# A change to a kernel

A Trainium2 kernel in Tile for eight cores. Each change is traced through the code before it is run; then its result is given, and at the end why.

## The inputs

The reference program's inputs, by name, type and shape, before any split over the cores:

~~~text
x: bfloat16 [16, 128, 512]
ctx_512: bfloat16 [16, 128, 128]
L0_ffn_gate_weight: bfloat16 [32, 512]
L0_ffn_e_bias: bfloat16 [32]
L0_ffn_w1: bfloat16 [32, 256, 512]
L0_ffn_w2: bfloat16 [32, 512, 256]
L0_ffn_w3: bfloat16 [32, 256, 512]
L0_ffn_shared_w1: bfloat16 [256, 512]
L0_ffn_shared_w2: bfloat16 [512, 256]
L0_ffn_shared_w3: bfloat16 [256, 512]
~~~

## The kernel

This version passes the check below. Parts that the changes do not touch are left out, as marked.

~~~python
import concourse.bass as bass
from concourse import mybir
FH = mybir.dt.float16
BF = mybir.dt.bfloat16
F32 = mybir.dt.float32
I32 = mybir.dt.int32
ALU = mybir.AluOpType
ACT = mybir.ActivationFunctionType
AX = mybir.AxisListType
CORES = ("core_a", "core_b", "hbm")
GROUPS = [list(range(8))]
D = 512
NE = 4
NT = 4
NF = 5
NS = NT * 128
# ... lines 17 to 27 left out
def kernel(tc, ins, outs):
# ... lines 29 to 31 left out
    xg = nc.dram_tensor("xg", [NPAD, D], BF)
    part = nc.dram_tensor("part", [NPAD, D], BF)
    with (
        tc.sbuf_pool(name="cst", bufs=1) as cst,
        tc.sbuf_pool(name="wts", bufs=1) as wts,
        tc.sbuf_pool(name="wk", bufs=2) as wk,
        tc.psum_pool(name="ps", bufs=1) as ps,
    ):
        def ps_s(shape, name, dt=F32):
            return ps.tile(shape, dt, name=name, tag="s", bufs=2)
        def ps_tp(shape, name, dt=BF):
            return ps.tile(shape, dt, name=name, tag="tp", bufs=2)
        def ps_av(shape, name, dt=F32):
            return ps.tile(shape, dt, name=name, tag="av", bufs=2)
        xs = cst.tile([128, 2, D], BF, name="xs")
        cx = cst.tile([128, 2, 128], BF, name="cx")
        nc.sync.dma_start(out=xs[:, 0, :], in_=x[0, :, :])
        nc.scalar.dma_start(out=cx[:], in_=ctxt[:, :, :].rearrange("b t f -> t b f"))
        nc.sync.dma_start(out=xs[:, 1, :], in_=x[1, :, :])
        gwn = cst.tile([32, D], BF, name="gwn")
        nc.scalar.dma_start(out=gwn[:], in_=ins["L0_ffn_gate_weight"][:, :])
        ebb = cst.tile([128, 32], BF, name="ebb")
        nc.scalar.dma_start(out=ebb[:], in_=ins["L0_ffn_e_bias"][:].unsqueeze(0).to_broadcast([128, 32]))
        NW = NE + 1
# ... lines 56 to 59 left out
        for e in [NE, 0, 1, 2, 3]:
            if e < NE:
                s1, s3, s2 = ins["L0_ffn_w1"][e], ins["L0_ffn_w3"][e], ins["L0_ffn_w2"][e]
            else:
                s1, s3, s2 = ins["L0_ffn_shared_w1"][:, :], ins["L0_ffn_shared_w3"][:, :], ins["L0_ffn_shared_w2"][:, :]
            nc.sync.dma_start(out=w1n[e], in_=s1.rearrange("(m p) d -> p m d", p=128))
# ... lines 66 to 72 stand in the diff
        cm = cst.tile([128, 2, 2, 8, 2, 2, 16], BF, name="cm")
        vx = cst.tile([128, 2, 8, 17], BF, name="vx")
        nc.vector.memzero(cm[:, 0])
        nc.vector.memzero(cm[:, 1])
        nc.vector.memset(vx[:, :, :, 16:17], 1.0)
        def copy_keys(b):
            for j in range(2):
                nc.gpsimd.tensor_copy(cm[:, b, j, :, :, j, :], cx[:, b, :].rearrange("p (k d) -> p k d", k=8).unsqueeze(2).to_broadcast([128, 8, 2, 16]))
        h1 = cst.tile([128, 2, D], F32, name="h1")
        q = cst.tile([128, 2, D], BF, name="q")
        qT = cst.tile([128, 2, 4, 128], BF, name="qT")
        kbd = cst.tile([128, 2, 4, 2, 128], BF, name="kbd")
        def stats(src, tag):
# ... lines 86 to 90 left out
            nc.vector.tensor_scalar(out=ve[:], in0=mv[:, 1:2], scalar1=EPS, scalar2=None, op0=ALU.add)
# ... lines 92 to 95 left out
        w1T = [wT[:, e, 0].rearrange("p (c i) -> p c i", c=4) for e in range(NW)]
        w3T = [wT[:, e, 1].rearrange("p (c i) -> p c i", c=4) for e in range(NW)]
        w2T = [wT[:, e, 2].rearrange("p (k d) -> p k d", k=2) for e in range(NW)]
        def w_unit(e, i, eng):
            tile, cols = (ps_tp([128, 1024], "wtp"), 0) if eng == "v" else (ps_s([128, 1024], "wts", BF), 0)
            tp = tile[:]
            for a in range(8):
# ... lines 103 to 106 left out
                nc.tensor.transpose(tp[:, 128 * a:128 * a + 128], src, ident[:])
            if eng == "v":
                nc.vector.tensor_copy(wT[:, e, i], tp)
            else:
                nc.scalar.activation(wT[:, e, i], tp, ACT.Copy)
        wunits = [(e, i) for e in [NE, 0, 1, 2, 3] for i in range(3)]
        def scores(b, cc, gp):
            sp = ps_s([128, 2, 2, 2, 128], "sp")
            for c2 in range(2):
                for j in range(2):
                    for gi in range(2):
                        rows = slice(64 * gp + 32 * gi, 64 * gp + 32 * gi + 32)
# ... lines 119 to 122 left out
        def keysT(b):
            ktp = ps_tp([128, 4, 2, 128], "ktp")
            for c in range(4):
                for j in range(2):
                    nc.tensor.transpose(ktp[:, c, j, :], cm[:, b, j, 2 * c:2 * c + 2].rearrange("p k r j d -> p (k r j d)"), ident[:])
            nc.vector.tensor_copy(kbd[:, b, 0:2], ktp[:, 0:2])
            nc.scalar.activation(kbd[:, b, 2:4], ktp[:, 2:4], ACT.Copy)
        def queriesT(b):
            qtp = ps_tp([128, 4, 128], "qtp")
            for c in range(4):
                nc.tensor.transpose(qtp[:, c, :], q[:, b, 128 * c:128 * c + 128], ident[:])
            nc.vector.tensor_copy(qT[:, b], qtp[:])
        def make_q(b, mv, r):
            rq = wk.tile([128, 1], F32, name="rq")
            nc.vector.tensor_scalar(out=rq[:], in0=r[:], scalar1=0.25, scalar2=None, op0=ALU.mult)
            nc.vector.tensor_scalar(out=q[:, b, :], in0=xs[:, b, :], scalar1=mv[:, 0:1], scalar2=rq[:], op0=ALU.subtract, op1=ALU.mult)
        def normalise(b, pT, v=None, bs=None):
            if v is None:
                v, bs = vx[:, b], slice(b, b + 1)
            for hf in range(2):
                av = ps_av([128, 16, 17], "av")
# ... lines 144 to 150 left out
                nc.vector.tensor_tensor(at[:, 0].rearrange("p (h d) -> p h d", d=16), av[:, :, 0:16], rc[:].unsqueeze(2).to_broadcast([128, 16, 16]), ALU.mult)
                cols = slice(256 * hf, 256 * hf + 256)
                nc.vector.tensor_tensor(h1[:, bs, cols], at[:], xs[:, bs, cols], ALU.add)
        ET = mybir.EngineType
# ... lines 155 to 161 stand in the diff
            copy_keys(1)
# ... lines 163 to 180 stand in the diff
            gwT = cst.tile([128, 4, 32], BF, name="gwT")
# ... lines 182 to 226 stand in the diff
                qTf = wk.tile([128, 4, 128], BF, name="qTf", bufs=1)
                kf = wk.tile([128, 4, 2, 128], BF, name="kf", bufs=1)
                vf = wk.tile([128, 8, 17], BF, name="vf", bufs=1)
                nc.vector.tensor_copy(qTf[:], qT[:, bass.ds(bi, 1)].rearrange("p b c t -> p (b c) t"))
# ... lines 231 to 233 left out
                for g in range(4):
# ... lines 235 to 237 left out
                    nc.vector.tensor_reduce(m[:, :, g, :], sp[:], axis=AX.X, op=ALU.max)
                mn = wk.tile([128, 4, 32], BF, name="mn")
                nc.vector.tensor_scalar(out=mn[:], in0=m[:].rearrange("p c g j -> p (c g j)").unsqueeze(1).to_broadcast([128, 4, 32]), scalar1=-1.0, scalar2=None, op0=ALU.mult)
                mtp = ps_tp([128, 128], "mtp")
                nc.tensor.transpose(mtp[:], mn[:].rearrange("p a h -> p (a h)"), ident[:])
# ... lines 243 to 245 left out
                for cc in range(2):
                    for gp in range(2):
                        sp = ps_s([128, 2, 2, 2, 128], "sp")
                        for gi in range(2):
                            g = 2 * gp + gi
                            rows = slice(32 * g, 32 * g + 32)
                            for c2 in range(2):
                                c = 2 * cc + c2
                                for j in range(2):
                                    h = 8 * c + 2 * g + j
                                    nc.tensor.matmul(sp[:, gi, c2, j, :], lhsT=kf[rows, c, j, :], rhs=qTf[rows, c, :], start=True, stop=False)
                                    nc.tensor.matmul(sp[:, gi, c2, j, :], lhsT=sel32[rows, h:h + 1].to_broadcast([32, 128]), rhs=mT[rows, :], start=False, stop=True)
# ... lines 258 to 261 left out
        xrow = [cst.tile([128, D], BF, name=f"xrow{b}") for b in range(2)]
        xnT = cst.tile([128, 4, 2, 128], BF, name="xnT")
        identh = cst.tile([128, 128], FH, name="identh")
        nc.gpsimd.tensor_copy(identh[:], ident[:])
# ... lines 266 to 275 left out
        dump = cst.tile([128, NF], F32, name="dump")
# ... lines 277 to 282 left out
        emask = cst.tile([128, 4], F32, name="emask")
# ... lines 284 to 292 left out
        basec = cst.tile([128, 4], FH, name="basec")
        nc.gpsimd.tensor_tensor(basec[:], bc_f[:], emask[:], ALU.mult)
        tc_i = cst.tile([128, 2], I32, name="tc_i")
# ... lines 296 to 305 left out
        nc.gpsimd.tensor_tensor(tcol2[:], tc_f[:], half2[:], ALU.mult)
        basea = cst.tile([128, 1], FH, name="basea")
        own = cst.tile([128, 4], F32, name="own")
        nc.gpsimd.tensor_tensor(own[:], basec[:], emask[:], ALU.mult)
        for e in range(1, 4):
            nc.gpsimd.tensor_tensor(own[:, 0:1], own[:, 0:1], own[:, e:e + 1], ALU.add)
        nc.gpsimd.tensor_copy(basea[:], own[:, 0:1])
        NK = 12
        ci = cst.tile([128, NK], I32, name="ci")
# ... lines 315 to 317 left out
        ci2 = cst.tile([128, NF], I32, name="ci2")
# ... lines 319 to 323 left out
        zrow = cst.tile([128, 2, D], BF, name="zrow")
# ... lines 325 to 327 left out
        for k in range(NF):
            rs = slice(NTOK + 128 * k, NTOK + 128 * k + 128)
            nc.sync.dma_start(out=part[rs, :], in_=zrow[:, 0, :])
            nc.sync.dma_start(out=xg[rs, :], in_=zrow[:, 0, :])
        with (
            tc.collective(replica_groups=GROUPS, shared_outs=[cme[:], xg[0:NTOK, :]], sems=3) as cc,
            tc.manual_schedule(engines={ET.PE, ET.Activation, ET.DVE}),
# ... lines 335 to 340 stand in the diff
                mv, r = sB[b]
                xn = wk.tile([128, D], F32, name="xn")
                mr_ = wk.tile([128, 1], F32, name="mr_")
# ... lines 344 to 377 stand in the diff
            sf = wk.tile([128, 2, 8, 4], F32, name="sf")
            nc.vector.tensor_tensor(sf[:].rearrange("p b g k -> p b (g k)"), sc[:], ebb[:].unsqueeze(1).to_broadcast([128, 2, 32]), ALU.add)
            hi = wk.tile([128, 2, 8, 2], F32, name="hi")
            lo = wk.tile([128, 2, 8, 2], F32, name="lo")
# ... lines 382 to 391 left out
            nc.vector.tensor_tensor(gs[:], t1[:], t2[:], ALU.add)
# ... lines 393 to 395 left out
            nc.vector.tensor_copy(v8[:, :, 4:8], v8[:, :, 0:1].to_broadcast([128, 2, 4]))
# ... lines 397 to 400 left out
            nc.vector.scalar_tensor_tensor(out=ms[:].rearrange("p b g k -> p (b g) k"), in0=gr[:].rearrange("p b g -> p (b g)").unsqueeze(2).to_broadcast([128, 16, 4]), scalar=-2.9e38, in1=sf[:].rearrange("p b g k -> p (b g) k"), op0=ALU.is_lt, op1=ALU.mult)
# ... lines 402 to 409 left out
            for b in range(2):
                nc.vector.scalar_tensor_tensor(out=cw[:, b], in0=mr[:, b], scalar=-2.9e38, in1=sc[:, b], op0=ALU.is_lt, op1=ALU.mult, accum_out=sw[:, b:b + 1])
            nc.vector.tensor_scalar(out=sw[:], in0=sw[:], scalar1=1e-20, scalar2=0.4, op0=ALU.add, op1=ALU.mult)
            nc.vector.reciprocal(sw[:], sw[:])
            cwn = wk.tile([128, 2, 32], FH, name="cwn")
            nc.vector.tensor_tensor(cwn[:], cw[:], sw[:].unsqueeze(2).to_broadcast([128, 2, 32]), ALU.mult)
            ctp = ps_tp([32, 2, 128], "ctp", FH)
# ... lines 417 to 422 stand in the diff
                cc.wait_inc(sems[b], incs[b], acquire=[xgv[:, b]])
        BC = lambda t, shape: t.to_broadcast(shape)
        mk = cst.tile([128, 64], F32, name="mk")
        cs = cst.tile([128, 64], F32, name="cs")
        mka = cst.tile([128, 2, 64], F32, name="mka")
        am = amask[:].unsqueeze(2).to_broadcast([128, 2, 64])
        off = cst.tile([128, 2], F32, name="off")
        oA = cst.tile([128, NS], FH, name="oA")
        oB = cst.tile([128, NS], FH, name="oB")
        vbd = cst.tile([128, 2, 64], FH, name="vbd")
        wbd = cst.tile([128, 2, 64], FH, name="wbd")
        bp2 = cst.tile([128, NT, 4], F32, name="bp2")
        idx = cst.tile([128, NT, NE], I32, name="idx")
        wv = cst.tile([128, NT, NE], F32, name="wv")
        nb = cst.tile([128, NE], F32, name="nb")
        ohs = [cst.tile([128, NS], FH, name=f"oh{pr}") for pr in range(2)]
        nc.gpsimd.tensor_tensor(wbd[:], cme[:].unsqueeze(1).to_broadcast([128, 2, 64]), am, ALU.mult)
        with tc.manual_schedule(engines={ET.PE, ET.Activation, ET.DVE}):
# ... lines 441 to 455 stand in the diff
                rw = slice(64 * pr, 64 * pr + 64)
                gp = ps_s([128, 2, 512], "gp")
# ... lines 458 to 468 stand in the diff
                ip = ps_av([128, NT, 2], "ip")
# ... lines 470 to 478 stand in the diff
                nc.tensor.matmul(gps[pr][:, 1, :], lhsT=wbd[rw].rearrange("p a t -> p (a t)"), rhs=o[rw], start=st, stop=not st)
            ow = wk.tile([128, NS], FH, name="ow")
            nc.vector.tensor_tensor(ow[:], gps[pr][:, 1, :], ohs[pr][:], ALU.mult)
            wvp = ps_av([128, NT, 2], "wvp")
            for j in range(NT):
                nc.tensor.matmul(wvp[:, j, :], lhsT=ow[:, 128 * j:128 * j + 128], rhs=ones2[:], start=True, stop=True)
            nc.vector.tensor_copy(wv[:, :, 2 * pr:2 * pr + 2], wvp[:])
        V = nc.vector
        S3 = [128, NE, NF]
        kx = cst.tile([128, NE, NK], F32, name="kx")
        X = cst.tile([128, NE], F32, name="X")
        Xc = cst.tile([128, NE], F32, name="Xc")
        Y = cst.tile([128, NE], F32, name="Y")
# ... lines 492 to 496 left out
        thA = cst.tile([128, NF], F32, name="thA")
        thB = cst.tile([128, NF], F32, name="thB")
        flx = cst.tile([128, NF + 1 + NE], F32, name="flx")
# ... lines 500 to 505 stand in the diff
            V.tensor_tensor(Y[:], Xc[:], X[:], ALU.subtract)
            fb = fio[:].unsqueeze(1).to_broadcast(S3)
            V.tensor_tensor(c1[:], Y[:].unsqueeze(2).to_broadcast(S3), fb, ALU.is_le)
            V.tensor_tensor(sel[:], Xc[:].unsqueeze(2).to_broadcast(S3), fb, ALU.is_gt)
            V.tensor_tensor(sel[:], sel[:], c1[:], ALU.mult)
            V.scalar_tensor_tensor(out=bs3[:], in0=Y[:].unsqueeze(2).to_broadcast(S3), scalar=-128.0, in1=thr[:, 0:NF].unsqueeze(1).to_broadcast(S3), op0=ALU.mult, op1=ALU.add)
            V.tensor_tensor(bs3[:], bs3[:], sel[:], ALU.mult)
            V.tensor_reduce(basef[:], bs3[:].rearrange("p e f -> p f e"), axis=AX.X, op=ALU.add)
            V.tensor_tensor(c1[:], sel[:], emask[:].unsqueeze(2).to_broadcast(S3), ALU.mult)
            V.tensor_reduce(selp[:], c1[:].rearrange("p e f -> p f e"), axis=AX.X, op=ALU.add)
            V.tensor_scalar(out=selp[:], in0=selp[:], scalar1=-8192.0, scalar2=8192.0, op0=ALU.mult, op1=ALU.add)
            V.tensor_tensor(selp[:], selp[:], basef[:], ALU.subtract)
            V.tensor_scalar(out=thA[:], in0=selp[:], scalar1=off[:, 0:1], scalar2=None, op0=ALU.add)
            V.tensor_scalar(out=thB[:], in0=selp[:], scalar1=off[:, 1:2], scalar2=None, op0=ALU.add)
            V.tensor_tensor(c1[:], sel[:], fio[:, 0:NE].unsqueeze(2).to_broadcast(S3), ALU.mult)
            V.tensor_reduce(flx[:, 0:NF], c1[:].rearrange("p e f -> p f e"), axis=AX.X, op=ALU.add)
            V.tensor_scalar(out=sb0[:], in0=Y[:], scalar1=float(NF), scalar2=None, op0=ALU.max)
            V.tensor_tensor(flx[:, NF + 1:], Xc[:], sb0[:], ALU.subtract)
            V.tensor_scalar(out=flx[:, NF + 1:], in0=flx[:, NF + 1:], scalar1=0.0, scalar2=None, op0=ALU.max)
            V.tensor_reduce(flx[:, NF:NF + 1], flx[:, NF + 1:], axis=AX.X, op=ALU.max)
            V.tensor_copy(flxi[:], flx[:])
            V.tensor_tensor(sb0[:], sb0[:], Y[:], ALU.subtract)
            V.tensor_scalar(out=sb0[:], in0=sb0[:], scalar1=128.0, scalar2=float(NS), op0=ALU.mult, op1=ALU.add)
# ... lines 529 to 534 left out
        fidx = cst.tile([128, NF], I32, name="fidx")
        fwv = cst.tile([128, NF], F32, name="fwv")
        fbp = cst.tile([128, NF], F32, name="fbp")
        def further_lists():
            SF = [128, NF, 128]
            ib = iota1[:, 0:128].unsqueeze(1).to_broadcast(SF)
            V.tensor_tensor(fA[:], ib, thA[:].unsqueeze(2).to_broadcast(SF), ALU.is_gt)
            V.tensor_tensor(fB[:], ib, thB[:].unsqueeze(2).to_broadcast(SF), ALU.is_gt)
            V.tensor_tensor(fA[:], fA[:], fB[:], ALU.subtract)
            V.tensor_tensor(iotab[:], iota1[0:64, 0:128].unsqueeze(1).to_broadcast([64, NF, 128]), basef[0:64, :].unsqueeze(2).to_broadcast([64, NF, 128]), ALU.add)
            V.tensor_tensor(v1[:], vbd[:, 0], vbd[:, 1], ALU.add)
            for l, dst, oth, op in ((v1, fo, iotab, ALU.is_equal), (cme, fw, fo, ALU.mult)):
                gp = ps_s([64, 2, 512], "fgp")
                for h, (f0, f1) in enumerate(((0, 4), (4, NF))):
                    n = 128 * (f1 - f0)
                    nc.tensor.matmul(gp[:, h, 0:n], lhsT=l[:], rhs=fA[:, f0:f1].rearrange("p f s -> p (f s)"), start=True, stop=True)
                    V.tensor_tensor(dst[:, f0:f1].rearrange("p f s -> p (f s)"), gp[:, h, 0:n], oth[:, f0:f1].rearrange("p f s -> p (f s)"), op)
            bp = ps_av([128, NF], "fbpp")
            for f in range(NF):
                nc.tensor.matmul(bp[:, f:f + 1], lhsT=fA[:, f], rhs=basea[:], start=True, stop=True)
            V.scalar_tensor_tensor(out=fbp[:], in0=bp[:], scalar=8192.0, in1=dump[:], op0=ALU.add, op1=ALU.min)
            ip = ps_av([128, 2, NF], "fip")
            for f in range(NF):
                nc.tensor.matmul(ip[:, 0, f:f + 1], lhsT=fo[:, f], rhs=tcol2[0:64, 0:1], start=True, stop=True)
                nc.tensor.matmul(ip[:, 1, f:f + 1], lhsT=fw[:, f], rhs=ones2[0:64, 0:1], start=True, stop=True)
            V.tensor_tensor(fidx[:], ip[:, 0], fbp[:], ALU.add)
            V.tensor_copy(fwv[:], ip[:, 1])
        res = h1
        aS = cst.tile([128, 2, 256], BF, name="aS")
        def shared_up():
            for mm in range(2):
                gu = ps_s([128, 2, 512], "gus")
                for i, w in enumerate((w1T, w3T)):
                    for c in range(4):
                        nc.tensor.matmul(gu[:, i, 0:256], lhsT=w[NE][:, c, 128 * mm:128 * mm + 128], rhs=xnT[:, c].rearrange("p b t -> p (b t)"), start=(c == 0), stop=(c == 3))
                sg = wk.tile([128, 512], F32, name="sg")
                nc.scalar.activation(sg[:, 0:256], gu[:, 0, 0:256], ACT.Silu)
                nc.vector.tensor_tensor(aS[:, mm, :], sg[:, 0:256], gu[:, 1, 0:256], ALU.mult)
        def shared_down():
            for b in range(2):
                yp = ps_av([128, D], "yp")
                for k in range(2):
# ... lines 577 to 592 stand in the diff
            for mm in range(2):
                gu = ps_s([128, 2, 512], "gu")
                for i, w in enumerate((w1, w3)):
                    for c in range(4):
                        nc.tensor.matmul(gu[:, i, 0:n], lhsT=w[:, c, 128 * mm:128 * mm + 128], rhs=xT[:, c, 0:n], start=(c == 0), stop=(c == 3))
# ... lines 598 to 609 stand in the diff
                    nc.scalar.activation(ys[:], yp[:], ACT.Copy, scale=wvs[j])
                sct = nc.gpsimd.indirect_dma_start(out=part[:, :], out_offset=bass.IndirectOffsetOnAxis(ap=idxs[j], axis=0), in_=ys[:], in_offset=None, compute_op=ALU.add)
                for o in cur:
                    tc.declare_no_dep(sct.ins, o.ins, reason="slots of one expert are distinct tokens")
# ... lines 614 to 626 stand in the diff
                nc.sync.dma_start(out=natw[:, 3 * f:3 * f + 3], in_=wT[:, bass.ds(ef, 1)].rearrange("p e u f -> p (e u) f"))
# ... lines 628 to 648 stand in the diff
            for e in range(NE):
                rw = slice(64 * (e // 2), 64 * (e // 2) + 64)
                a = e % 2
                extra = nc.values_load(flxi[0:1, NF + 1 + e:NF + 2 + e], min_val=0, max_val=16)
                nc.vector.tensor_copy(sb[:], sb0[:, e:e + 1])
                with tc.For_i(0, extra, 1):
                    iot = wk.tile([128, 128], F32, name="iot")
                    nc.vector.tensor_scalar(out=iot[:], in0=iota1[:, 0:128], scalar1=sb[:], scalar2=None, op0=ALU.add)
                    nc.vector.tensor_scalar(out=sb[:], in0=sb[:], scalar1=128.0, scalar2=None, op0=ALU.add)
                    xA = wk.tile([128, 128], FH, name="xA")
                    nc.vector.tensor_scalar(out=xA[:], in0=iot[:], scalar1=off[:, 0:1], scalar2=None, op0=ALU.is_gt)
                    xB = wk.tile([128, 128], FH, name="xB")
                    nc.vector.tensor_scalar(out=xB[:], in0=iot[:], scalar1=off[:, 1:2], scalar2=-1.0, op0=ALU.is_gt, op1=ALU.mult)
                    bp = ps_av([128, 1], "bpo")
                    nc.tensor.matmul(bp[:], lhsT=xA[:], rhs=basec[:, e:e + 1], start=True, stop=False)
                    nc.tensor.matmul(bp[:], lhsT=xB[:], rhs=basec[:, e:e + 1], start=False, stop=True)
                    bpo = wk.tile([128, 1], F32, name="bpo2")
                    nc.vector.scalar_tensor_tensor(out=bpo[:], in0=bp[:], scalar=8192.0, in1=dump[:, 0:1], op0=ALU.add, op1=ALU.min)
                    gp = ps_s([128, 2, 512], "gpo")
                    for i, l in enumerate((vbd, wbd)):
# ... lines 669 to 673 left out
                    nc.vector.tensor_tensor(owo[:], gp[:, 1, 0:128], oho[:], ALU.mult)
                    ipo = ps_av([128, 2], "ipo")
                    nc.tensor.matmul(ipo[:, 0:1], lhsT=oho[:], rhs=tcol2[:, a:a + 1], start=True, stop=True)
                    nc.tensor.matmul(ipo[:, 1:2], lhsT=owo[:], rhs=ones2[:, a:a + 1], start=True, stop=True)
                    idxo = wk.tile([128, 1], I32, name="idxo")
                    nc.vector.tensor_tensor(idxo[:], ipo[:, 0:1], bpo[:], ALU.add)
                    wvo = wk.tile([128, 1], F32, name="wvo")
                    nc.vector.tensor_copy(wvo[:], ipo[:, 1:2])
                    xr = wk.tile([128, D], BF, name="xr", bufs=8)
                    nc.gpsimd.indirect_dma_start(out=xr[:], out_offset=None, in_=xg[:, :], in_offset=bass.IndirectOffsetOnAxis(ap=idxo[:], axis=0))
                    tp = ps_tp([128, 4, 128], "gtp2")
                    for c in range(4):
                        nc.tensor.transpose(tp[:, c, :], xr[:, 128 * c:128 * c + 128], ident[:])
                    xTo = wk.tile([128, 4, 128], BF, name="xTo")
                    nc.vector.tensor_copy(xTo[:], tp[:])
                    aTo = wk.tile([128, 2, 128], BF, name="aTo")
                    for mm in range(2):
                        gu = ps_s([128, 2, 512], "gu")
                        for i, wT in enumerate((w1T, w3T)):
                            for c in range(4):
                                nc.tensor.matmul(gu[:, i, 0:128], lhsT=wT[e][:, c, 128 * mm:128 * mm + 128], rhs=xTo[:, c], start=(c == 0), stop=(c == 3))
                        sg = wk.tile([128, 512], F32, name="sg")
                        nc.scalar.activation(sg[:, 0:128], gu[:, 0, 0:128], ACT.Silu)
                        nc.vector.tensor_tensor(aTo[:, mm], sg[:, 0:128], gu[:, 1, 0:128], ALU.mult)
# ... lines 698 to 704 stand in the diff
                        tc.add_manual_dep(sct.ins, o.ins.name, SYNC, reason="same rows may be accumulated by the last expert")
        a2 = [natw[:, 4 * b:4 * b + 4].rearrange("p u (r d) -> p (u r) d", r=2) for b in range(2)]
        fa = [cst.tile([128, 8, D], BF, name=f"fa_{b}") for b in range(2)]
        with tc.collective(replica_groups=GROUPS, shared_outs=a2 + [t[:] for t in fa], sems=4) as cc:
            sems = cc.sems
            incs = []
            for b in range(2):
                incs.append(cc.remote_dma_broadcast_einops(a2[b], partv[:, b], remote_sem=sems[b], rearrange="R S p f -> S p R f"))
# ... lines 713 to 718 stand in the diff
                for rr in range(8):
                    nc.tensor.matmul(yp[:], lhsT=ident[:], rhs=a2[b][:, rr, :], start=(rr == 0), stop=(rr == 7))
                nc.vector.tensor_tensor(fin[:], yp[:], res[:, b, :], ALU.add)
                incs.append(cc.remote_dma_broadcast_einops(fa[b][:], fin[:], remote_sem=sems[2 + b], repeat="R p f -> S p R f"))
# ... lines 723 to 726 left out
~~~

## The check

Each version is built for the chip and then run in the instruction-level simulator with its race detector on. The run must end, and the outputs must be finite and agree with the reference within bounds. A version can fail by a data race, a semaphore race, a deadlock, NaN or inf, wrong values, a read of memory that it has not written, or a refusal by the build. The simulator fills memory that was never written with NaN and refuses most reads of bytes that still belong to an earlier tile. Tile gives a tile its slot at its first write; tiles of one tag take their slots in the order in which the code first writes them, while other ready work may be reordered; a deadlock over slots is found when the kernel is built.

## Change 1, to the kernel above

~~~diff
--- before.py
+++ after.py
@@ -66,7 +66,7 @@
             nc.sync.dma_start(out=w3n[e], in_=s3.rearrange("(m p) d -> p m d", p=128))
             nc.sync.dma_start(out=w2n[e], in_=s2.rearrange("(c p) i -> p c i", p=128))
         ident = cst.tile([128, 128], BF, name="ident")
-        nc.gpsimd.memset(ident[:], 1.0)
+        nc.vector.memset(ident[:], 1.0)
         nc.gpsimd.affine_select(ident[:], ident[:], pattern=[[-1, 128]], compare_op=ALU.is_equal, fill=0.0, base=0, channel_multiplier=1)
         mhalf = cst.tile([128, 2], F32, name="mhalf")
         nc.gpsimd.memset(mhalf[:], -0.5)
@@ -155,7 +155,26 @@
         def take(n, eng):
             for _ in range(n):
                 w_unit(*wunits.pop(0), eng)
+        sel32 = cst.tile([128, 32], BF, name="sel32")
+        eye2 = cst.tile([2, 2], F32, name="eye2")
+        mx = cst.tile([128, 2], F32, name="mx")
+        ksq = cst.tile([128, 2, 128], F32, name="ksq")
+        qsq = [cst.tile([128, D], BF, name=f"qsq{b}") for b in range(2)]
+        qn = cst.tile([128, 64], F32, name="qn")
+        kn = cst.tile([128, 16], F32, name="kn")
+        mxb = cst.tile([128, 2], BF, name="mxb")
+        mr2 = cst.tile([2, 1], F32, name="mr2")
+        mqs = cst.tile([1, 2], F32, name="mqs")
+        safe = cst.tile([1, 1], F32, name="safe")
+        unsafe = cst.tile([1, 1], I32, name="unsafe")
+        zw = cst.tile([128, D], BF, name="zw")
+        nc.vector.memset(zw[:], 0.0)
+        def warm(n, dm):
+            for _ in range(n):
+                nc.tensor.matmul(dm[:], lhsT=zw[:, 0:128], rhs=zw[:], start=True, stop=True)
         with tc.manual_schedule(engines={ET.PE, ET.Activation, ET.DVE, ET.Pool}):
+            dm = ps_av([128, D], "dm")
+            warm(5, dm)
             copy_keys(0)
             s0 = stats(xs[:, 0, :], "l1")
             s1 = stats(xs[:, 1, :], "l1")
@@ -163,18 +182,25 @@
             for b in range(2):
                 nc.gpsimd.tensor_copy(vx[:, b, :, 0:16], cx[:, b, :].rearrange("p (k d) -> p k d", k=8))
             keysT(0)
+            warm(2, dm)
             make_q(0, *s0)
             queriesT(0)
-            take(1, "a")
             make_q(1, *s1)
             pA = {}
             pA[0, 0, 0] = scores(0, 0, 0)
             pA[0, 0, 1] = scores(0, 0, 1)
             keysT(1)
             queriesT(1)
+            nc.gpsimd.tensor_tensor(ksq[:], cx[:], cx[:], ALU.mult)
+            for b in range(2):
+                nc.gpsimd.tensor_tensor(qsq[b][:], q[:, b], q[:, b], ALU.mult)
+            nc.gpsimd.tensor_copy(eye2[:], ident[0:2, 0:2])
             pA[0, 1, 0] = scores(0, 1, 0)
             take(1, "v")
+            nc.vector.tensor_reduce(kn[:], ksq[:].rearrange("p b (k d) -> p (b k) d", d=16), axis=AX.X, op=ALU.add)
+            nc.vector.tensor_reduce(mx[:, 1:2], kn[:], axis=AX.X, op=ALU.max)
             pA[0, 1, 1] = scores(0, 1, 1)
+            take(1, "v")
             gtp = ps_tp([128, 4, 32], "gtp")
             for c in range(4):
                 nc.tensor.transpose(gtp[:, c, :], gwn[:, 128 * c:128 * c + 128], ident[0:32, 0:32])
@@ -182,45 +208,29 @@
             nc.vector.tensor_copy(gwT[:], gtp[:])
             pA[1, 0, 0] = scores(1, 0, 0)
             take(1, "v")
+            nc.vector.tensor_reduce(qn[:, 0:32], qsq[0][:].rearrange("p (h d) -> p h d", d=16), axis=AX.X, op=ALU.add)
             normalise(0, [[pA[0, c, g] for g in range(2)] for c in range(2)])
             pA[1, 0, 1] = scores(1, 0, 1)
             take(1, "v")
+            nc.vector.tensor_reduce(qn[:, 32:64], qsq[1][:].rearrange("p (h d) -> p h d", d=16), axis=AX.X, op=ALU.add)
+            nc.vector.tensor_reduce(mx[:, 0:1], qn[:], axis=AX.X, op=ALU.max)
+            nc.vector.tensor_scalar(out=mxb[:], in0=mx[:], scalar1=1.02, scalar2=None, op0=ALU.mult)
             pA[1, 1, 0] = scores(1, 1, 0)
             take(1, "v")
+            mp = ps_tp([2, 128], "mp")
+            nc.tensor.transpose(mp[:], mxb[:], ident[:])
+            nc.vector.tensor_reduce(mr2[:], mp[:], axis=AX.X, op=ALU.max)
             pA[1, 1, 1] = scores(1, 1, 1)
-            take(2, "v")
+            take(1, "v")
+            mq = ps_tp([1, 2], "mq", F32)
+            nc.tensor.matmul(mq[:], lhsT=mr2[:], rhs=eye2[:], start=True, stop=True)
+            nc.vector.tensor_copy(mqs[:], mq[:])
+            nc.vector.tensor_scalar(out=safe[:], in0=mqs[:, 0:1], scalar1=mqs[:, 1:2], scalar2=3600.0, op0=ALU.mult, op1=ALU.is_le)
+            nc.vector.tensor_scalar(out=unsafe[:], in0=safe[:], scalar1=-1.0, scalar2=1.0, op0=ALU.mult, op1=ALU.add)
+            take(1, "v")
+            with nc.allow_low_precision(reason="0/1 values"):
+                nc.vector.tensor_reduce(sel32[:], ident[:].rearrange("p (g h) -> p h g", g=4), axis=AX.X, op=ALU.add)
             normalise(1, [[pA[1, c, g] for g in range(2)] for c in range(2)])
-        sel32 = cst.tile([128, 32], BF, name="sel32")
-        with nc.allow_low_precision(reason="0/1 values"):
-            nc.vector.tensor_reduce(sel32[:], ident[:].rearrange("p (g h) -> p h g", g=4), axis=AX.X, op=ALU.add)
-        mx = cst.tile([128, 2], F32, name="mx")
-        ksq = cst.tile([128, 2, 128], F32, name="ksq")
-        nc.gpsimd.tensor_tensor(ksq[:], cx[:], cx[:], ALU.mult)
-        qn = cst.tile([128, 64], F32, name="qn")
-        kn = cst.tile([128, 16], F32, name="kn")
-        for b in range(2):
-            qsq = wk.tile([128, D], F32, name="xn")
-            nc.gpsimd.tensor_tensor(qsq[:], q[:, b], q[:, b], ALU.mult)
-            nc.vector.tensor_reduce(qn[:, 32 * b:32 * b + 32], qsq[:].rearrange("p (h d) -> p h d", d=16), axis=AX.X, op=ALU.add)
-        nc.vector.tensor_reduce(kn[:], ksq[:].rearrange("p b (k d) -> p (b k) d", d=16), axis=AX.X, op=ALU.add)
-        nc.vector.tensor_reduce(mx[:, 1:2], kn[:], axis=AX.X, op=ALU.max)
-        nc.vector.tensor_reduce(mx[:, 0:1], qn[:], axis=AX.X, op=ALU.max)
-        mxb = cst.tile([128, 2], BF, name="mxb")
-        nc.vector.tensor_scalar(out=mxb[:], in0=mx[:], scalar1=1.02, scalar2=None, op0=ALU.mult)
-        mp = ps_tp([2, 128], "mp")
-        nc.tensor.transpose(mp[:], mxb[:], ident[:])
-        mr2 = cst.tile([2, 1], F32, name="mr2")
-        nc.vector.tensor_reduce(mr2[:], mp[:], axis=AX.X, op=ALU.max)
-        eye2 = cst.tile([2, 2], F32, name="eye2")
-        nc.gpsimd.tensor_copy(eye2[:], ident[0:2, 0:2])
-        safe = cst.tile([1, 1], F32, name="safe")
-        mq = ps_av([1, 2], "mq")
-        nc.tensor.matmul(mq[:], lhsT=mr2[:], rhs=eye2[:], start=True, stop=True)
-        mqs = cst.tile([1, 2], F32, name="mqs")
-        nc.vector.tensor_copy(mqs[:], mq[:])
-        unsafe = cst.tile([1, 1], I32, name="unsafe")
-        nc.vector.tensor_scalar(out=safe[:], in0=mqs[:, 0:1], scalar1=mqs[:, 1:2], scalar2=3600.0, op0=ALU.mult, op1=ALU.is_le)
-        nc.vector.tensor_scalar(out=unsafe[:], in0=safe[:], scalar1=-1.0, scalar2=1.0, op0=ALU.mult, op1=ALU.add)
         slow = nc.values_load(unsafe[0:1, 0:1], min_val=0, max_val=1)
         with tc.If(slow > 0):
             with tc.For_i(0, 2, 1) as bi:
@@ -335,6 +345,8 @@
         ):
             sems = cc.sems
             incs = [None] * 3
+            dm = ps_av([128, D], "dm")
+            warm(8, dm)
             sB = [stats(h1[:, b, :], "l2") for b in range(2)]
             xns, xlos, xtps = [], [], []
             for b in range(2):
@@ -344,34 +356,33 @@
                 nc.vector.tensor_scalar(out=mr_[:], in0=mv[:, 0:1], scalar1=r[:], scalar2=-1.0, op0=ALU.mult, op1=ALU.mult)
                 nc.vector.tensor_scalar(out=xrow[b][:], in0=h1[:, b, :], scalar1=r[:], scalar2=mr_[:], op0=ALU.mult, op1=ALU.add)
                 nc.scalar.activation(xn[:], h1[:, b, :], ACT.Identity, bias=mr_[:], scale=r[:])
-                xns.append(xn)
                 incs[b] = cc.remote_dma_broadcast_einops(xgv[:, b], xrow[b][:], remote_sem=sems[b], repeat="R p f -> S R p f")
                 xtp = ps_tp([128, 2, 4, 128], "xtp")
+                for c in range(4):
+                    nc.tensor.transpose(xtp[:, 0, c, :], xrow[b][:, 128 * c:128 * c + 128], ident[:])
+                xlo = wk.tile([128, D], BF, name="xlo")
+                nc.vector.tensor_tensor(xlo[:], xn[:], xrow[b][:], ALU.subtract)
                 xtps.append(xtp)
-            take(1, "a")
-            for b in range(2):
-                xlo = wk.tile([128, D], BF, name="xlo")
-                nc.vector.tensor_tensor(xlo[:], xns[b][:], xrow[b][:], ALU.subtract)
                 xlos.append(xlo)
-            for b in range(2):
-                for c in range(4):
-                    nc.tensor.transpose(xtps[b][:, 0, c, :], xrow[b][:, 128 * c:128 * c + 128], ident[:])
+                warm(1, dm)
+            lg = ps_av([128, 2, 32], "lg")
+            for b in range(2):
                 for c in range(4):
                     nc.tensor.transpose(xtps[b][:, 1, c, :], xlos[b][:, 128 * c:128 * c + 128], ident[:])
                 xloT = wk.tile([128, 4, 128], BF, name="xloT")
                 nc.vector.tensor_copy(xnT[:, :, b, :], xtps[b][:, 0])
                 nc.scalar.activation(xloT[:], xtps[b][:, 1], ACT.Copy)
-                xlos[b] = xloT
-            lg = ps_av([128, 2, 32], "lg")
-            for b in range(2):
+                warm(1, dm)
                 for c in range(4):
                     nc.tensor.matmul(lg[:, b, :], lhsT=xnT[:, c, b, :], rhs=gwT[:, c, :], start=(c == 0), stop=False)
                 for c in range(4):
-                    nc.tensor.matmul(lg[:, b, :], lhsT=xlos[b][:, c, :], rhs=gwT[:, c, :], start=False, stop=(c == 3))
+                    nc.tensor.matmul(lg[:, b, :], lhsT=xloT[:, c, :], rhs=gwT[:, c, :], start=False, stop=(c == 3))
             G2 = [128, 2, 8]
             en = wk.tile([128, 2, 32], F32, name="en")
             nc.scalar.activation(en[:], lg[:], ACT.Exp, scale=-1.0)
-            take(len(wunits), "a")
+            for _ in range(4):
+                take(1, "a")
+                warm(2, dm)
             nc.vector.tensor_scalar(out=en[:], in0=en[:], scalar1=1.0, scalar2=None, op0=ALU.add)
             sc = wk.tile([128, 2, 32], F32, name="sc")
             nc.vector.reciprocal(sc[:], en[:])
@@ -417,6 +428,8 @@
             for b in range(2):
                 nc.tensor.transpose(ctp[:, b], cwn[:, b], identh[:])
             nc.vector.tensor_copy(cT[:], ctp[:])
+            take(len(wunits), "a")
+            warm(3, dm)
             incs[2] = cc.remote_dma_broadcast_einops(cme[:], cT[:].rearrange("e b t -> e (b t)"), remote_sem=sems[2], rearrange="R (S e) (g t) -> S (e R g) t", sizes={"e": 4, "g": 4})
             cc.wait_inc(sems[2], incs[2], acquire=[cme[:]])
             for b in range(2):
@@ -441,15 +454,13 @@
             nc.vector.tensor_scalar(out=mk[:], in0=cme[:], scalar1=0.0, scalar2=None, op0=ALU.is_gt)
             nc.vector.tensor_tensor_scan(cs[:], mk[:], zeros64[:], 0.0, ALU.add, ALU.add)
             nc.vector.tensor_tensor(mka[:], mk[:].unsqueeze(1).to_broadcast([128, 2, 64]), am, ALU.mult)
-            offp = ps_av([128, 2 + NE], "offp")
+            offp = ps_tp([128, 2], "offp", F32)
             for i in range(2):
                 nc.tensor.matmul(offp[:, i:i + 1], lhsT=tri[:, i], rhs=cs[:, 63:64], start=True, stop=True)
-            nc.tensor.matmul(offp[:, 2:2 + NE], lhsT=cs[:, 63:64].to_broadcast([128, 128]), rhs=emask[:], start=True, stop=True)
             nc.vector.tensor_copy(off[:], offp[:, 0:2])
+            nc.vector.scalar_tensor_tensor(out=vbd[:], in0=cs[:].unsqueeze(1).to_broadcast([128, 2, 64]), scalar=off[:, 0:1], in1=mka[:], op0=ALU.add, op1=ALU.mult)
             nc.vector.tensor_scalar(out=oA[:], in0=iota1[:], scalar1=off[:, 0:1], scalar2=None, op0=ALU.is_gt)
-            nc.vector.scalar_tensor_tensor(out=vbd[:], in0=cs[:].unsqueeze(1).to_broadcast([128, 2, 64]), scalar=off[:, 0:1], in1=mka[:], op0=ALU.add, op1=ALU.mult)
             nc.vector.tensor_scalar(out=oB[:], in0=iota1[:], scalar1=off[:, 1:2], scalar2=-1.0, op0=ALU.is_gt, op1=ALU.mult)
-            nc.vector.tensor_copy(nb[:], offp[:, 2:2 + NE])
             bp = ps_av([128, NT, 4], "bp")
             gps = []
             for pr in range(2):
@@ -458,11 +469,6 @@
                 gps.append(gp)
                 for o, st in ((oA, True), (oB, False)):
                     nc.tensor.matmul(gp[:, 0, :], lhsT=vbd[rw].rearrange("p a t -> p (a t)"), rhs=o[rw], start=st, stop=not st)
-                if pr == 0:
-                    for j in range(NT):
-                        nc.tensor.matmul(bp[:, j, :], lhsT=oA[:, 128 * j:128 * j + 128], rhs=basec[:], start=True, stop=False)
-                        nc.tensor.matmul(bp[:, j, :], lhsT=oB[:, 128 * j:128 * j + 128], rhs=basec[:], start=False, stop=True)
-                    nc.vector.scalar_tensor_tensor(out=bp2[:], in0=bp[:], scalar=8192.0, in1=dump[:, 0:NT].unsqueeze(2).to_broadcast([128, NT, 4]), op0=ALU.add, op1=ALU.min)
             ips = []
             for pr in range(2):
                 nc.vector.tensor_tensor(ohs[pr][:], gps[pr][:, 0, :], iota1[:], ALU.is_equal)
@@ -470,9 +476,15 @@
                 ips.append(ip)
                 for j in range(NT):
                     nc.tensor.matmul(ip[:, j, :], lhsT=ohs[pr][:, 128 * j:128 * j + 128], rhs=tcol2[:], start=True, stop=True)
-                if pr:
-                    for k in range(2):
-                        nc.vector.tensor_tensor(idx[:, :, 2 * k:2 * k + 2], ips[k][:], bp2[:, :, 2 * k:2 * k + 2], ALU.add)
+                if pr == 0:
+                    for j in range(NT):
+                        nc.tensor.matmul(bp[:, j, :], lhsT=oA[:, 128 * j:128 * j + 128], rhs=basec[:], start=True, stop=False)
+                        nc.tensor.matmul(bp[:, j, :], lhsT=oB[:, 128 * j:128 * j + 128], rhs=basec[:], start=False, stop=True)
+                    nc.vector.scalar_tensor_tensor(out=bp2[:], in0=bp[:], scalar=8192.0, in1=dump[:, 0:NT].unsqueeze(2).to_broadcast([128, NT, 4]), op0=ALU.add, op1=ALU.min)
+                if pr == 0:
+                    nc.vector.tensor_tensor(idx[:, :, 0:2], ips[0][:], bp2[:, :, 0:2], ALU.add)
+                else:
+                    nc.vector.tensor_tensor(idx[:, :, 2:4], ips[1][:], bp2[:, :, 2:4], ALU.add)
         for pr in range(2):
             rw = slice(64 * pr, 64 * pr + 64)
             for o, st in ((oA, True), (oB, False)):
@@ -500,6 +512,9 @@
         flxi = cst.tile([128, NF + 1 + NE], I32, name="flxi")
         sb0 = cst.tile([128, NE], F32, name="sb0")
         def plan():
+            nbp = ps_av([128, NE], "nbp")
+            nc.tensor.matmul(nbp[:], lhsT=cs[:, 63:64].to_broadcast([128, 128]), rhs=emask[:], start=True, stop=True)
+            V.tensor_copy(nb[:], nbp[:])
             V.tensor_tensor(kx[:], nb[:].unsqueeze(2).to_broadcast([128, NE, NK]), thr[:].unsqueeze(1).to_broadcast([128, NE, NK]), ALU.is_gt)
             V.tensor_reduce(X[:], kx[:], axis=AX.X, op=ALU.add)
             V.tensor_tensor_scan(Xc[:], X[:], zeros64[:, 0:NE], 0.0, ALU.add, ALU.add)
@@ -577,16 +592,19 @@
                     nc.tensor.matmul(yp[:], lhsT=aS[:, k, 128 * b:128 * b + 128], rhs=w2T[NE][:, k, :], start=(k == 0), stop=(k == 1))
                 nc.vector.tensor_tensor(res[:, b, :], yp[:], h1[:, b, :], ALU.add)
         SYNC = mybir.DependencyInfo(mybir.DependencyClass.Sync, mybir.DependencyReason.DATA)
-        prev = []
-        def gather(icol, xT, j):
+        prev, pprev = [], []
+        xrs = {}
+        def gather(key, icol):
             xr = wk.tile([128, D], BF, name="xr", bufs=8)
             nc.gpsimd.indirect_dma_start(out=xr[:], out_offset=None, in_=xg[:, :], in_offset=bass.IndirectOffsetOnAxis(ap=icol, axis=0))
+            xrs[key] = xr
+        def rowsT(key, xT, j):
             tp = ps_tp([128, 4, 128], "gtp2")
             for c in range(4):
-                nc.tensor.transpose(tp[:, c, :], xr[:, 128 * c:128 * c + 128], ident[:])
+                nc.tensor.transpose(tp[:, c, :], xrs[key][:, 128 * c:128 * c + 128], ident[:])
             nc.vector.tensor_copy(xT[:, :, 128 * j:128 * j + 128], tp[:])
-        def ffn_tiles(w1, w3, w2, xT, idxs, wvs):
-            nonlocal prev
+        def ffn_tiles(w1, w3, w2, xT, idxs, wvs, same=False):
+            nonlocal prev, pprev
             nt = len(idxs)
             n = 128 * nt
             aT = wk.tile([128, 2, NS], BF, name="aT")
@@ -598,12 +616,15 @@
                 sg = wk.tile([128, 512], F32, name="sg")
                 nc.scalar.activation(sg[:, 0:n], gu[:, 0, 0:n], ACT.Silu)
                 nc.vector.tensor_tensor(aT[:, mm, 0:n], sg[:, 0:n], gu[:, 1, 0:n], ALU.mult)
-            cur = []
+            if same:
+                cur, prev = prev, pprev
+            else:
+                cur = []
             for j in range(nt):
                 yp = ps_av([128, D], "yp")
                 for k in range(2):
                     nc.tensor.matmul(yp[:], lhsT=aT[:, k, 128 * j:128 * j + 128], rhs=w2[:, k, :], start=(k == 0), stop=(k == 1))
-                ys = wk.tile([128, D], BF, name="ys", bufs=4)
+                ys = wk.tile([128, D], BF, name="ys", bufs=6)
                 if j == 1:
                     nc.vector.tensor_scalar(out=ys[:], in0=yp[:], scalar1=wvs[j], scalar2=None, op0=ALU.mult)
                 else:
@@ -614,13 +635,14 @@
                 for o in prev:
                     tc.add_manual_dep(sct.ins, o.ins.name, SYNC, reason="same rows may be accumulated by the tiles before")
                 cur.append(sct)
-            prev = cur
-        def expert(e):
+            pprev, prev = prev, cur
+        def expert(e, parts):
             xT = wk.tile([128, 4, NS], BF, name="xT")
-            ic = [idx[:, j, e:e + 1] for j in range(NT)]
-            for j in range(NT):
-                gather(ic[j], xT, j)
-            ffn_tiles(w1T[e], w3T[e], w2T[e], xT, ic, [wv[:, j, e:e + 1] for j in range(NT)])
+            for j0, j1 in parts:
+                for j in range(j0, j1):
+                    rowsT((e, j), xT, j)
+                sl = slice(128 * j0, 128 * j1)
+                ffn_tiles(w1T[e], w3T[e], w2T[e], xT[:, :, sl], [idx[:, j, e:e + 1] for j in range(j0, j1)], [wv[:, j, e:e + 1] for j in range(j0, j1)], j0 > 0)
         def further_weights():
             for f in range(NF):
                 ef = nc.values_load(flxi[0:1, f:f + 1], min_val=0, max_val=NE - 1, engines=[ET.SP])
@@ -628,21 +650,42 @@
         def further(f):
             xT = wk.tile([128, 4, 128], BF, name="xTf")
             ic = fidx[:, f:f + 1]
-            gather(ic, xT, 0)
+            rowsT(("f", f), xT, 0)
             ffn_tiles(natw[:, 3 * f].rearrange("p (c i) -> p c i", c=4), natw[:, 3 * f + 1].rearrange("p (c i) -> p c i", c=4), natw[:, 3 * f + 2].rearrange("p (k d) -> p k d", k=2), xT, [ic], [fwv[:, f:f + 1]])
-        shared_up()
-        plan()
-        further_weights()
-        expert(0)
-        further_lists()
-        shared_down()
-        expert(1)
-        further(0)
-        expert(2)
-        for f in (1, 2, 3):
-            further(f)
-        expert(3)
-        further(4)
+        tiles = []
+        for u in ((0,), ("f", 0), (1,), ("f", 1), ("f", 2), (2,), ("f", 3), ("f", 4), (3,)):
+            if len(u) == 2:
+                tiles.append((u, fidx[:, u[1]:u[1] + 1]))
+            else:
+                tiles += [((u[0], j), idx[:, j, u[0]:u[0] + 1]) for j in range(NT)]
+        def G(n):
+            for _ in range(n):
+                gather(*tiles.pop(0))
+        ALL = [(0, NT)]
+        with tc.manual_schedule(engines={ET.Pool}):
+            G(4)
+            shared_up()
+            plan()
+            further_weights()
+            further_lists()
+            G(4)
+            expert(0, ALL)
+            G(2)
+            shared_down()
+            further(0)
+            G(2)
+            expert(1, ALL)
+            G(2)
+            further(1)
+            G(2)
+            further(2)
+            G(2)
+            expert(2, ALL)
+            G(2)
+            further(3)
+            G(1)
+            further(4)
+            expert(3, [(0, 2), (2, NT)])
         more = nc.values_load(flxi[0:1, NF:NF + 1], min_val=0, max_val=16)
         with tc.If(more > 0, preferred_fallthrough_block=False):
             sb = cst.tile([128, 1], F32, name="sb")
@@ -698,7 +741,7 @@
                     yp = ps_av([128, D], "yp")
                     for k in range(2):
                         nc.tensor.matmul(yp[:], lhsT=aTo[:, k], rhs=w2T[e][:, k, :], start=(k == 0), stop=(k == 1))
-                    ys = wk.tile([128, D], BF, name="ys", bufs=4)
+                    ys = wk.tile([128, D], BF, name="ys", bufs=6)
                     nc.scalar.activation(ys[:], yp[:], ACT.Copy, scale=wvo[:])
                     sct = nc.gpsimd.indirect_dma_start(out=part[:, :], out_offset=bass.IndirectOffsetOnAxis(ap=idxo[:], axis=0), in_=ys[:], in_offset=None, compute_op=ALU.add)
                     for o in prev:
@@ -713,6 +756,8 @@
                 for o in prev:
                     tc.add_manual_dep(cc.last_trigger.ins, o.ins.name, SYNC, reason="every scatter of the last expert")
             for b in range(2):
+                dm = ps_tp([128, D], "dm", F32)
+                warm(24 if b == 0 else 2, dm)
                 cc.wait_inc(sems[b], incs[b], acquire=[a2[b]])
                 fin = cst.tile([128, D], BF, name=f"fin{b}")
                 yp = ps_av([128, D], "yp")
~~~

### Trace

1. Hunks in order.
 - The `ident` memset moves from gpsimd to vector.
 - The check chain (`sel32`, `ksq`, `qsq`, `mx`, `mq`, `safe`, `unsafe`) moves into the first manual block. `qsq` becomes two BF tiles in `cst`, `mq` moves from tag av to tp, and `zw`, `warm` and an av tile `dm` are new.
 - The first collective block gets its own `dm`, merged xlo loops and moved `take` calls.
 - `offp` goes to tag tp, and the `nb` matmul moves into `plan`. `bp`, `bp2` and the idx adds are re-ordered.
 - `gather` splits into `gather` and `rowsT`. `ffn_tiles` gains `same`, `ys` gets 6 buffers, and the Pool order is manual.
 - The last collective block gets a tp tile `dm`.

2. PSUM banks. Tag s holds [128,2,2,2,128] F32, 4096 bytes, so two slots take 4 banks. Tag tp held at most 1024 BF, 2048 bytes. The new `ps_tp([128, D], "dm", F32)` is 512×4 = 2048 bytes, so tp still takes 2 banks. Tag av holds D F32, 2048 bytes, 2 banks. The sum is 8 of 8, unchanged.

3. `ident` is written by vector, then `affine_select` on gpsimd reads and writes it. Both go through one tile, so Tile orders them, and every transpose follows the select.

4. First `dm`: can it starve av? It is first written by `warm(5, dm)` and last by `warm(2, dm)`, before either `normalise`. The printed av users there are the two `av` tiles of each call, so at least one slot is free and the second returns early. `zw` is filled by `nc.vector.memset(zw[:], 0.0)` before the block. `dm` is never read, so its content does not matter, and repeated matmuls with `start=True` stay on one engine.

5. Moved check chain. In the printed lines Pool order is `copy_keys`, `vx` copies, `ksq`, `qsq[0]`, `qsq[1]`, `eye2`. `qsq[1]` needs `make_q(1, *s1)`, which stands earlier on DVE. DVE's `kn` reduce needs `ksq`, earlier on Pool. `mx[:, 1:2]` and `mx[:, 0:1]` are both written before `mxb`. The transpose of BF `mxb` goes to BF `mp`, so the types match. `mr2` is F32 [2,1] and `eye2` F32 [2,2], giving [1,2] in the F32 `mq`. Every wait points backwards in code order, so no cycle forms.

6. Do BF squares harm the values? Rounding is about 0.4 percent at most per square, while `mxb` multiplies by 1.02, though BF rounding of `mxb` also uses some of that. The result only picks the slow path against 3600, so a slight shift does not alter a good output. `sel32` is reduced under `allow_low_precision` and is needed first in the slow path, after the block.

7. tp in the first block: `wtp`, `gtp`, `mp`, `mq` are each copied or reduced on DVE before the second-next tile is written. `take` counts: the printed calls take seven units with "v", then four with "a" in the loop, so `take(len(wunits), "a")` gets 15 − 11 = 4. No pop meets an empty list. All three users of `wT` (`shared_up`, `further_weights`, experts) come later.

8. First collective block. av: `dm` holds one slot from `warm(8, dm)` to `warm(3, dm)`, `lg` the other. Does a third av tile appear between? `ctp` is tp, the `take` calls with "a" use s, and the printed lines have none; some selection lines are left out. tp: `xtps[0]` and `xtps[1]` hold both slots until the copies of the second loop, and `ctp` comes afterwards. No warm matmul lands in the bank of `lg`. The group of `lg[:, 0, :]` runs to `stop=(c == 3)` before b=1 issues `start=True`. That matters because, as the Trainium skill's page "PSUM — Partial Sum Buffer" states, a first matmul clears written bits over the whole bank; a finished sum keeps its data.

9. `xlo` and `xloT`: `xlo` reads `xn[:]` and `xrow[b][:]`, both written just above in the same trip. `xlos` keeps two `xlo` tiles in two slots. The logits now take `xloT[:, c, :]` in the trip that writes it.

10. Slot order after moving `bp`. First writes on av are now `ip` of pr=0, `bp`, `ip` of pr=1. The third needs the slot of either of the first two. Their readers, `bp2` and behind it `idx[:, :, 0:2]` from `ips[0][:]`, stand in trip 0, and PE writes `bp` before trip 1. So a slot returns without a cycle. `idx[:, :, 2:4]` is filled in trip 1 from `bp2`, still valid in SBUF. `offp` shrinks to two columns, both written before `nc.vector.tensor_copy(off[:], offp[:, 0:2])`.

11. `nb`: the first printed reader is the `kx` line in `plan`. The new matmul and `V.tensor_copy(nb[:], nbp[:])` stand directly above it. `cs` and `emask` are finished by then.

12. Gather counts. `tiles` has 4+1+4+1+1+4+1+1+4 = 21 entries, and G takes 4+4+2+2+2+2+2+2+1 = 21. First two groups: (0,0..3), f0, (1,0..2), eight slots full. f0 needs `fidx`, written by `further_lists` before that G. After `expert(0, ALL)` four remain; G(2) adds (1,3), f1: six. `further(0)` leaves five, and G(2) brings f2, (2,0): seven. `expert(1)` finds all four of its rows. Middle: three left, plus (2,1),(2,2), minus f1, plus (2,3), f3, minus f2, plus f4, (3,0): seven. `expert(2)` leaves three; G(2) five, `further(3)` four, G(1) five, then f4 and expert 3 consume all. No gather waits on a release that stands later, and every key exists in `xrs` before `rowsT` reads it.

13. Could Pool order and `ys` lock each other? A scatter waits for its `ys`, whose writer waits at most for the sixth scatter before, earlier on Pool. A gather between them waits on transposes of earlier code. All edges point backwards.

14. `same` by hand. f4 leaves `prev=[f4]`. Part (0,2): `cur=[]`, two scatters wait on f4; then `pprev=[f4]`, `prev=[a,b]`. Part (2,4): `cur, prev = prev, pprev` gives `cur=[a,b]`, `prev=[f4]`. The scatters c and d are declared independent of a, b and wait on f4. At the end `prev=[a,b,c,d]`, which the overflow path and `cc.last_trigger` use. The slots of one expert are distinct tokens, so unordered accumulation meets no common real row. The dump rows already take that treatment within an expert of four tiles.

15. The slices `xT[:, :, sl]` have 256 columns, matching `n = 256`; `idxs` and `wvs` have two entries. Final `dm` in tp holds one slot per trip, and no other tp user is printed there. `zw` is alive in `cst`.

16. SBUF grows by 2 KiB (`qsq`), 1 KiB (`zw`), 2 KiB (`ys`) and crumbs per partition. The total cannot be formed from printed lines.

17. Forecast: no fault was reached. The riskiest new access is the last expert's second scatter group; `cur, prev = prev, pprev` closes it. Residual doubt lies in left-out av users and SBUF space. The version should pass.

Verdict before the run: it passes the check (chance of passing: 80 in 100).

### Result

The version passed the check.

## Why change 1 passed

A near version read memory that it had not written, or went out of bounds:

~~~text
concourse.bass_interp.WorkerFailure: Worker process crashed during simulation: 1 (exit code 1), 2 (exit code 1), 3 (exit code 1), 4 (exit code 1), 5 (exit code 1), 6 (exit code 1), 7 (exit code 1), 8 (exit code 1)
Worker 1 raised RuntimeError: Attempt to read data for sbuf tensor wT_145 (id: 19) accessed memory that's partially uninitialized
(The other workers' errors are in this exception's `raised`, and on stderr.)
~~~

From that version to this one:

~~~diff
--- before.py
+++ after.py
@@ -429,5 +429,5 @@
                 nc.tensor.transpose(ctp[:, b], cwn[:, b], identh[:])
             nc.vector.tensor_copy(cT[:], ctp[:])
-            take(3, "a")
+            take(len(wunits), "a")
             warm(3, dm)
             incs[2] = cc.remote_dma_broadcast_einops(cme[:], cT[:].rearrange("e b t -> e (b t)"), remote_sem=sems[2], rearrange="R (S e) (g t) -> S (e R g) t", sizes={"e": 4, "g": 4})
~~~

The place where this could most easily have broken is the count of weight units. `wunits` holds 5 × 3 = 15 pairs, and the change scatters the `take` calls that fill `wT`. The first manual block now makes seven `take(1, "v")` calls. The loop `for _ in range(4)` makes four `take(1, "a")` calls, so 11 are done and four are left. `take(len(wunits), "a")` takes whatever is left, so every slice of `wT` is written before the experts and `further_weights` read it.

The near version has `take(3, "a")` there. It writes 14 units, and the last pair, `(3, 2)`, is never transposed. That slice is `w2T[3]`, the down projection of the last expert. Its run crashed on all eight workers, and worker 1 reported "sbuf tensor wT_145 (id: 19) accessed memory that's partially uninitialized".

The message does not name the reader. Likely it is the DMA in `further_weights`, which copies `wT[:, bass.ds(ef, 1)]` for a run-time `ef`. The deciding rule, that a read of never-written bytes is refused, here for `wT`, comes from the message and is shown for that read only; the count comes from the code.

On a chip. No chip run of this version is shown, and a pass in the simulator leaves that open.

The trace in hindsight. The forecast was right. Step 7 decided it: seven units with "v", four with "a", and "15 − 11 = 4"; the near version's failure with three agrees with that remainder. No step is found to mislead the forecast, though step 7's "All three users of `wT`" is short: `shared_down` (`w2T[NE]`) and the overflow path read it too, and they also come later. Step 12's gather sum (21 of 21) and step 14's `prev` lists recount the same. Step 8 rested partly on left-out selection lines and step 16 on a total that could not be formed; the pass settles for the check both that no further av tile blocks there and that the space suffices. Step 7 named readers of `wT` but not which slice a short count would leave empty: `(3, 2)`.

To carry over. When a change moves or splits calls that consume a fixed work list, count the calls against the list and see that the last one drains it by its length; a constant one too small leaves the slice of the list's last entry unwritten.
